# A change to a kernel

A Trainium2 kernel in raw Bass. Each change is traced through the code before it is run; then its result is given, and at the end why.

## The inputs

From the reference program:

~~~python
kernel_name = 'mk_xattn_ffn_d1_seqx_r4_8e2e26'
~~~

The reference program's inputs, by name, type and shape:

~~~text
x: float32 [4, 512, 256]
ctx_768: float32 [4, 512, 192]
L0_xattn_Wq: float32 [256, 256]
L0_xattn_bq: float32 [256]
L0_xattn_Wk: float32 [192, 256]
L0_xattn_bk: float32 [256]
L0_xattn_Wv: float32 [192, 256]
L0_xattn_bv: float32 [256]
L0_ffn_Wr: float32 [8, 256]
L0_ffn_W1: float32 [8, 1024, 256]
L0_ffn_b1: float32 [8, 1024]
L0_ffn_W2: float32 [8, 256, 1024]
L0_ffn_b2: float32 [8, 256]
~~~

## The kernel

This version passes the check below. Parts that the changes do not touch are left out, as marked.

~~~python
import math
from contextlib import ExitStack
import concourse.bass as bass
from concourse import mybir
F32 = mybir.dt.float32
F16 = mybir.dt.float16
BF16 = mybir.dt.bfloat16
I32 = mybir.dt.int32
ALU = mybir.AluOpType
ACT = mybir.ActivationFunctionType
AX = mybir.AxisListType
P = 128
B, LQ, D = 4, 512, 256
LK, TXT = 512, 192
E, M = 8, 1024
EPS = 1e-5
LEAST = -3e38
SCALE = float(D) ** -0.5
QT = LQ // P
KT = LK // P
NT = B * QT
DC = D // P
MC = M // P
TXT2 = TXT - P
FEAT = TXT + 1
PART = [P, FEAT - P]
N = NT * P
META = 4
ROW = D + META
TR = 2 * P
REGION = TR + N
UNITS = 2 * E
RING = 4
STAGE = list(range(RING + 1)) + [(u - RING - 1) % RING for u in range(RING + 1, UNITS)]
XBUF = 3
WARM2 = 5
WARM3 = 6
MQ = MC // 4
FIRST_E = E - 1
MINI = -(-((B - 2) * LQ - FIRST_E * (P - 1)) // P)
EARLY = -(-(2 * (B - 1) * LQ - MINI * P - E * (TR - 1)) // TR)
BLOCKS = (2 * N - MINI * P - EARLY * TR + E * (P - 1)) // P
SINGLES = E - 1
PAIRS = (BLOCKS - SINGLES) // 2
LATE = PAIRS + SINGLES
SLOTS = EARLY + LATE + MINI
FIRST_LATE = MINI + EARLY
SEG = 2 * E
XB = 2
MB = 6
WARM = 14
def expert_tiles():
    pairs = list(range(EARLY + PAIRS))
    singles = list(range(EARLY + PAIRS, EARLY + LATE))
    alone = EARLY + PAIRS - SINGLES - 1
    first = list(range(EARLY + LATE, SLOTS))
    return first + pairs[:alone] + [s for both in zip(pairs[alone:-1], singles) for s in both] + pairs[-1:]
TILES = expert_tiles()
NTILES = len(TILES)
LAST = NTILES - 1
def is_pair(t):
    return TILES[t] < EARLY + PAIRS
def halves(t):
    return 2 if is_pair(t) else 1
def width(t):
    return P * halves(t)
def chunks(t):
    return MQ * 2 // halves(t)
def groups(t):
    return MC // chunks(t)
BEFORE = [sum(halves(k) for k in range(t)) for t in range(NTILES + 1)]
GROUPS = [sum(groups(k) for k in range(t)) for t in range(NTILES + 1)]
def projection_order():
    def steps(name, b, count):
        return [(name, b, k) for k in range(count)]
# ... lines 76 to 88 left out
def taken_by_vector(use):
    return use[0] in ("rank", "sum", "qb") or use[0:2] == ("v", 0)
def build(nc, x, ctxT, WqT, bq, WkT, WvB, WrT, W1T, b1, W2T, b2, rows, out):
    uses = projection_order()
    with ExitStack() as ctx:
        def psum(name, shape, dt=F32):
            return ctx.enter_context(nc.psum_tensor(name, shape, dt))
        def sem(name):
            return ctx.enter_context(nc.semaphore(name))
        def sb(name, shape, dt=F32, scope=ctx):
            return scope.enter_context(nc.sbuf_tensor(name, shape, dt))
# ... lines 100 to 104 left out
        before = sb("before", [P, P], BF16)
# ... lines 106 to 126 left out
        power = sb("power", [P, UNITS, 2], I32)
        up = sb("up", [P, UNITS, 2], I32)
        down = sb("down", [P, UNITS, 2], I32)
        undo = sb("undo", [P, E])
# ... lines 131 to 172 left out
        def sa(name, shape, dt=F32):
            return sb(name, shape, dt, attn)
        staged = sa("staged", [P, RING, DC * M])
# ... lines 176 to 196 left out
        def sm(name, shape, dt=F32):
            return sb(name, shape, dt, moe)
        gh = sm("gh", [P, 2, MC, TR], F16)
        b2_sb = sm("b2_sb", [P, E, D])
        y1 = sm("y1", [P, 2, D])
# ... lines 202 to 257 left out
        high_ready = sem("high_ready")
        low_ready = sem("low_ready")
        chain = sem("chain")
        tables_ready = sem("tables_ready")
# ... lines 262 to 266 left out
        h_full = sem("h_full")
        g_ready = sem("g_ready")
        gs_ready = sem("gs_ready")
        y_full = sem("y_full")
        y_ready = sem("y_ready")
        g_high = sem("g_high")
        y_biased = sem("y_biased")
        gated = sem("gated")
        warmed = sem("warmed")
        def bank_of(*use):
            return proj[uses[use] % 2]
        def unit_tiles(u):
            e = u // 2
            return (w1h[:, e, :], w1l[:, e, :]) if u % 2 == 0 else (w2h[:, e, :], w2l[:, e, :])
        def rows_in(t):
            return 16 * (t // XB + 1)
        def metas_in(t):
            return 16 * (t // MB + 1)
        def split_of(t, m):
            return GROUPS[t] + m // chunks(t) + 1
        block = ctx.enter_context(nc.Block())
        @block.sync
        def _(sp):
            def load_unit(u):
                earlier = [k for k in range(u) if STAGE[k] == STAGE[u]]
                if earlier:
                    sp.wait_ge(low_ready, earlier[-1] + 1)
                src = W1T[u // 2] if u % 2 == 0 else W2T[u // 2]
                c = DC if u % 2 == 0 else MC
                sp.dma_start(stages[STAGE[u]].rearrange("p (c n) -> p c n", c=c),
                             src.rearrange("(c p) n -> p c n", p=P)).then_inc(staged_in[STAGE[u]], 16)
            def load_ctx(b):
                if b >= 2:
                    sp.wait_ge(s_full, QT * (b - 1))
                sp.dma_start(ctx_sb[b % 2][:, 0, :], ctxT[b, 0:P, :]).then_inc(ctx_in[b % 2], 16)
                sp.dma_start(ctx_sb[b % 2][0:TXT2, 1, :], ctxT[b, P:TXT, :]).then_inc(ctx_in[b % 2], 16)
            def load_x(b):
                if b >= XBUF:
                    sp.wait_ge(xn2_ready, b - XBUF + 1)
                    sp.wait_ge(stored, 16 * (b - XBUF + 1))
                sp.dma_start(x_sb[b % XBUF], x[b].rearrange("(t p) d -> p t d", p=P)).then_inc(x_in[b % XBUF], 16)
# ... lines 308 to 331 left out
            def load_rows(t):
                if t >= XB:
                    sp.wait_ge(h_full, GROUPS[t - XB + 1])
                if t >= MB:
                    sp.wait_ge(added, 16 * BEFORE[t - MB + 1])
                slot, wide = TILES[t], width(t)
                first = sp.value_load(row_of[0:1, slot:slot + 1], min_val=0, max_val=E * REGION - wide)
                sp.dma_start_transpose(xT[:, t % XB, :, 0:wide],
                                       rows[bass.ds(first, wide), 0:D].bitcast(F16)).then_inc(xt_in[t % XB], 16)
                sp.dma_start(xm[:, t % MB, 0:halves(t), :],
                             rows[bass.ds(first, wide), D:ROW].rearrange("(h p) d -> p h d", p=P)).then_inc(meta_in[t % MB], 16)
            sp.wait_ge(tables_ready, 1)
            sp.wait_ge(pads_set, 16 * E)
# ... lines 345 to 352 left out
            load_rows(MINI)
            sp.wait_ge(low_ready, UNITS - 1)
            sp.dma_start(b2_sb[:], b2.partition_broadcast(P)).then_inc(b2_in, 16)
            for t in range(MINI + 1, FIRST_LATE):
                load_rows(t)
            sp.wait_ge(tables_ready, 3)
            for i in range(4):
                sp.wait_ge(sent[i], 16 * QT * 2)
            for t in range(FIRST_LATE, NTILES):
                load_rows(t)
            sp.wait_ge(spare_set, 16)
# ... lines 364 to 366 left out
        def _(pool):
# ... lines 368 to 401 left out
            def rsqrt(which, b, var, done):
                pool.wait_ge(var, b + 1)
                nc.gpsimd.tensor_tensor(rstd[:, which, b * QT:(b + 1) * QT], vare[:, which, b * QT:(b + 1) * QT],
                                        half[:, b * QT:(b + 1) * QT], ALU.pow).then_inc(done, 1)
            def second_over_first(b):
                pool.wait_ge(gap_ready, b + 1)
                nc.gpsimd.tensor_tensor(ratio[:], euler[:], gap[:], ALU.pow).then_inc(ratio_ready, 1)
            def send_rows(b, k, tiles=range(QT), paced=False):
                pool.wait_ge(gate_ready, b + 1)
                pool.wait_ge(row_split, 2 * (b + 1))
                for q in tiles:
                    landing = sent[2 * (b % 2) + q % 2]
                    ahead = (k * QT + q) // 2
                    if paced and ahead:
                        pool.wait_ge(landing, 16 * (QT * (b // 2) + ahead))
                    pool.indirect_dma_start(out=rows, out_offset=bass.IndirectOffsetOnAxis(ap=place[:, b, k, q:q + 1], axis=0),
                                            in_=send[b % 2][:, q, :], in_offset=None).then_inc(landing, 16)
            rsqrt(0, 0, ln_var, ln_rstd)
            for b in range(B):
# ... lines 421 to 440 left out
            def scatter(t):
                for r in range(halves(t)):
                    pool.wait_ge(y_ready, BEFORE[t] + r + 1)
                    if r == 0:
                        pool.wait_ge(added, 16 * (BEFORE[t] + r))
                    pool.indirect_dma_start(out=out, out_offset=bass.IndirectOffsetOnAxis(
                                                ap=xm[:, t % MB, r, META - 1:META].bitcast(I32), axis=0),
                                            in_=y2[:, t % 2, r, :], in_offset=None, compute_op=ALU.add).then_inc(added, 16)
            second_over_first(B - 1)
            pool.wait_ge(stored, 16 * (B - 1))
# ... lines 451 to 457 left out
            send_rows(B - 1, 1, range(2, QT), paced=True)
            for t in range(3, FIRST_LATE):
                scatter(t)
            pool.wait_ge(stored, 16 * B)
            for t in range(FIRST_LATE, NTILES):
                scatter(t)
        @block.tensor
        def _(pe):
# ... lines 466 to 468 left out
            def begin(use):
                n = uses[use]
                if n >= 2:
                    pe.wait_ge(proj_free[n % 2], n // 2)
                return proj[n % 2]
            def taken(use):
                pe.wait_ge(proj_free[uses[use] % 2], uses[use] // 2 + 1)
            def fold():
# ... lines 477 to 489 left out
                i.then_inc(proj_full, 1)
            def values(b, chunks=range(KT)):
                if b == 0:
                    pe.wait_ge(wv_in, 32)
                    pe.wait_ge(ones_row, 2)
                pe.wait_ge(ctx_in[b % 2], 32 * (b // 2 + 1))
                for k in chunks:
                    bank = begin(("v", b, k))
                    for t in range(2):
                        i = nc.tensor.matmul(bank[:, 0:D], ctx_sb[b % 2][0:PART[t], t, k * P:(k + 1) * P],
                                             wv_sb[0:PART[t], t, :], start=(t == 0), stop=(t == 1))
                    i.then_inc(proj_full, 1)
            def turn_rows(name, b, src):
                for c in range(DC):
                    bank = begin((name, b, c))
                    for q in range(QT):
                        i = nc.tensor.transpose(bank[:, q * P:(q + 1) * P], src[:, q, c * P:(c + 1) * P], ident[:])
                    i.then_inc(proj_full, 1)
            def turn_x(b):
                if b == 0:
                    pe.wait_ge(consts, 1)
                pe.wait_ge(xn_ready, b + 1)
                turn_rows("xt", b, xn)
            def queries(b):
                if b == 0:
                    pe.wait_ge(qb_ready, 1)
                taken(("xt", b, 0))
                taken(("xt", b, 1))
                for c in range(2):
                    bank = begin(("q", b, c))
                    for t in range(DC):
                        i = nc.tensor.matmul(bank[0:PART[c], 0:LQ], a_sb[:, t, c * P:c * P + PART[c]], normT[:, t, :],
                                             start=(t == 0), stop=(t == DC - 1))
                    i.then_inc(proj_full, 1)
            def scores(b, q):
                n = QT * b + q
                if q == 0:
                    taken(("q", b, 0))
                    taken(("q", b, 1))
                if n >= 2:
                    pe.wait_ge(p_ready, n - 1)
                for c in range(DC):
                    i = nc.tensor.matmul(s_ps[n % 2][:, 0:LK], qT[0:PART[c], c, q * P:(q + 1) * P], ctx_sb[b % 2][0:PART[c], c, :],
                                         start=(c == 0), stop=(c == DC - 1))
                i.then_inc(s_full, 1)
            def turn_probs(b, q):
                n = QT * b + q
                pe.wait_ge(p_ready, n + 1)
                if n >= 2:
                    pe.wait_ge(pt_ready, n - 1)
                for k in range(KT):
                    i = nc.tensor.transpose(t_ps[n % 2][:, k * P:(k + 1) * P], probs[:, n % 2, k * P:(k + 1) * P], ident[:])
                i.then_inc(t_full, 1)
# ... lines 543 to 554 left out
            def turn_normal(b):
                pe.wait_ge(xn2_ready, b + 1)
                turn_rows("x2t", b, xn2)
            def logits(b):
                pe.wait_ge(wr_in, 16)
                bank = begin(("logits", b, 0))
                taken(("x2t", b, 0))
                taken(("x2t", b, 1))
                for q in range(QT):
                    for c in range(DC):
                        i = nc.tensor.matmul(bank[:, q * E:(q + 1) * E], normT[:, c, q * P:(q + 1) * P],
                                             wr_sb[:, c, :], start=(c == 0), stop=(c == DC - 1))
                i.then_inc(proj_full, 1)
# ... lines 568 to 580 left out
            def add_all(e):
                if e == 0:
                    pe.wait_ge(b1q_ready, 1)
                pe.wait_ge(squared, 2 * (e + 1))
                bank = begin(("sum", e, 0))
                if e == 0:
                    nc.tensor.matmul(bank[:, 2:2 + UNITS], ones32[:], sq[:, :, 1], start=True, stop=True)
                nc.tensor.matmul(bank[:, 0:2], ones32[:], sq[:, 2 * e:2 * e + 2, 0],
                                 start=True, stop=True).then_inc(proj_full, 1)
            def keep_warm(n, bank=o_ps[0]):
                for k in range(n):
                    nc.tensor.matmul(bank[:], busy[:, 0:P], busy[:], start=True, stop=True)
# ... lines 593 to 639 left out
            def hidden(t, e, piece):
                m, part = piece // 2, piece % 2
                if piece == 0:
                    pe.wait_ge(xt_in[t % XB], rows_in(t))
                group = GROUPS[t] + m // chunks(t)
                if m % chunks(t) == 0 and part == 0 and group >= 4:
                    pe.wait_ge(g_ready, group - 3)
                to = (m % chunks(t)) * width(t)
                for k in range(part * 3, part * 3 + 3):
                    w, x_at = ((w1h, 0), (w1h, DC), (w1l, 0))[k // DC]
                    c = k % DC
                    at = c * M + m * P
                    i = nc.tensor.matmul(h_ps[group % 4][:, to:to + width(t)],
                                         w[:, bass.ds(e, 1), at:at + P].rearrange("p a n -> p (a n)"),
                                         xT[:, t % XB, x_at + c, 0:width(t)],
                                         start=(k == 0), stop=(k == 3 * DC - 1))
                if m % chunks(t) == chunks(t) - 1 and part == 1:
                    i.then_inc(h_full, 1)
            def second(t, e, r, m):
                n = BEFORE[t] + r
                if m == 0 and n >= 2:
                    pe.wait_ge(y_biased, n - 1)
                if r == 0 and m % chunks(t) == 0:
                    pe.wait_ge(gs_ready, split_of(t, m))
                parts = ((gh, w2h), (gh, w2l), (gl, w2h))
                for k, (l, w) in enumerate(parts):
                    i = nc.tensor.matmul(y_ps[n % 2][:, 0:D], l[:, t % 2, m, r * P:(r + 1) * P],
                                         w[:, bass.ds(e, 1), m * D:(m + 1) * D].rearrange("p a n -> p (a n)"),
                                         start=(m == 0 and k == 0), stop=(m == MC - 1 and k == 2))
                if m == MC - 1:
                    i.then_inc(y_full, 1)
            def expert(t):
                slot = TILES[t]
                if t == 0:
                    pe.wait_ge(tables_ready, 1)
                if t == MINI:
                    pe.wait_ge(tables_ready, 2)
                return pe.value_load(expert_of[0:1, slot:slot + 1], min_val=0, max_val=E - 1)
            def firsts(t, e, s):
                if t == 0:
                    pe.wait_ge(low_ready, 2 * FIRST_E - 1)
                if t == MINI:
                    pe.wait_ge(low_ready, UNITS - 1)
                for piece in range(2 * s * chunks(t), 2 * (s + 1) * chunks(t)):
                    hidden(t, e, piece)
            def seconds(t, e, r, s):
                if t == 0:
                    pe.wait_ge(low_ready, 2 * FIRST_E)
                if t == MINI:
                    pe.wait_ge(low_ready, UNITS)
                for m in range(s * chunks(t), (s + 1) * chunks(t)):
                    second(t, e, r, m)
            b = B - 1
# ... lines 693 to 728 left out
            for t in range(MINI, LAST - 1):
                if t + 1 == FIRST_LATE:
                    pe.wait_ge(tables_ready, 3)
                then = expert(t + 1)
# ... lines 733 to 750 left out
        def _(act):
            act.dma_start(bq_sb[:], bq).then_inc(b_in, 16)
            act.dma_start(b1_sb[:], b1).then_inc(b_in, 16)
            def take(use, out_ap, in_ap, bias=None, scale=1.0):
                n = uses[use]
                if taken_by_vector(use):
                    return
                act.wait_ge(proj_full, n + 1)
                if bias is None:
                    nc.scalar.activation(out_ap, in_ap, ACT.Copy, scale=scale).then_inc(proj_free[n % 2], 1)
                else:
                    nc.scalar.activation(out_ap, in_ap, ACT.Identity, bias=bias, scale=scale).then_inc(proj_free[n % 2], 1)
            def soft(b, q):
                n = QT * b + q
                act.wait_ge(max_ready, n + 1)
                if n >= 2:
                    act.wait_ge(t_full, n - 1)
                nc.scalar.activation(probs[:, n % 2, :], s_ps[n % 2][:, 0:LK], ACT.Exp, bias=negmax[:, n:n + 1],
                                     accum_out=rowsum[:, n:n + 1]).then_inc(p_ready, 1)
            def take_turned(b, q):
                n = QT * b + q
                act.wait_ge(t_full, n + 1)
                if n >= 2:
                    act.wait_ge(o_full, n - 1)
                nc.scalar.activation(probsT[:, n % 2, :, :].rearrange("p a b -> p (a b)"), t_ps[n % 2][:],
                                     ACT.Copy).then_inc(pt_ready, 1)
            def square(u):
                if u == UNITS - 1:
                    act.wait_ge(xn_ready, B)
                    act.wait_ge(proj_full, uses["xt", B - 1, 1] + 1)
                if u == 0:
                    act.wait_ge(consts, 1)
                act.wait_ge(staged_in[STAGE[u]], 16 * STAGE[0:u + 1].count(STAGE[u]))
                nc.scalar.activation(unit_tiles(u)[u < UNITS - 1].bitcast(BF16), stages[STAGE[u]], ACT.Square,
                                     accum_out=sq[:, u, 0:1]).then_inc(squared, 1)
            def high(u):
                if u == UNITS - 2:
                    act.wait_ge(stored, 16 * (B - 1))
                act.wait_ge(scale_ready, u // 2 + 1)
                nc.scalar.activation(unit_tiles(u)[0], stages[STAGE[u]], ACT.Copy,
                                     scale=up[:, u, 0:1].bitcast(F32)).then_inc(high_ready, 1)
            def folded():
                for c in range(DC):
                    take(("a", 0, c), a_sb[:, c, 0:FEAT], bank_of("a", 0, c)[:, 0:FEAT])
            def value(b, k):
                take(("v", b, k), v_sb[:, k, :], bank_of("v", b, k)[:, 0:D])
            def query(b, c):
                if b == 0:
                    act.wait_ge(qb_ready, 1)
                take(("q", b, c), qT[0:PART[c], c, :], bank_of("q", b, c)[0:PART[c], 0:LQ],
                     bias=qb_sb[0:PART[c], c:c + 1], scale=SCALE)
            def turned_rows(name, b):
                for c in range(DC):
                    take((name, b, c), normT[:, c, :], bank_of(name, b, c)[:])
            def store(b):
                act.wait_ge(x2_ready, QT * (b + 1))
                if b:
                    act.wait_ge(stored, 16 * b)
                act.dma_start(out[b * LQ:(b + 1) * LQ, :].rearrange("(t p) d -> p t d", p=P),
                              x_sb[b % XBUF]).then_inc(stored, 16)
            def take_logits(b):
                take(("logits", b, 0), lg[:].rearrange("p a b -> p (a b)"), bank_of("logits", b, 0)[:, 0:QT * E])
# ... lines 813 to 840 left out
            value(b + 1, 2)
            value(b + 1, 3)
            square(u + 5)
            store(b)
            for b in range(1, B - 1):
                u = QT * b
                soft(b, 0)
                turned_rows("x2t", b - 1)
                soft(b, 1)
                take_turned(b, 0)
                take_logits(b - 1)
                soft(b, 2)
                high(u)
                take_turned(b, 1)
                square(u + 2)
                turned_rows("xt", b + 1)
                high(u + 1)
                soft(b, 3)
                take_turned(b, 2)
                query(b + 1, 0)
                square(u + 3)
                query(b + 1, 1)
                take_turned(b, 3)
                square(u + 4)
                high(u + 2)
                value(b + 1, 0)
                value(b + 1, 1)
                high(u + 3)
                store(b)
                value(b + 1, 2)
                value(b + 1, 3)
                square(u + 5)
            def load_gelu():
                nc.scalar.activation(warm[:, 1:2], warm[:, 0:1], ACT.Gelu).then_inc(warmed, 1)
            def expert(t):
                slot = TILES[t]
                if t == 0:
                    act.wait_ge(down_ready, 1)
                    act.wait_ge(tables_ready, 1)
                if t == MINI:
                    act.wait_ge(tables_ready, 2)
                return act.value_load(expert_of[0:1, slot:slot + 1], min_val=0, max_val=E - 1)
            def gelu(t, s, e):
                group = GROUPS[t] + s
                if group == 0:
                    act.wait_ge(warmed, 1)
                act.wait_ge(h_full, group + 1)
                if t:
                    act.wait_ge(gs_ready, split_of(t - 1, (s + 1) * chunks(t) - 1))
                for m in range(s * chunks(t), (s + 1) * chunks(t)):
                    at = (m % chunks(t)) * width(t)
                    i = nc.scalar.activation(g[:, m, 0:width(t)], h_ps[group % 4][:, at:at + width(t)], ACT.Gelu,
                                             bias=b1_sb[:, bass.ds(e, 1), m:m + 1].rearrange("p a n -> p (a n)"),
                                             scale=down[:, bass.ds(e * 2, 1), 0:1].rearrange("p a n -> p (a n)").bitcast(F32))
                i.then_inc(g_ready, 1)
            b = B - 1
            u = QT * b
            soft(b, 0)
            soft(b, 1)
            turned_rows("x2t", b - 1)
            square(u + 2)
            take_logits(b - 1)
            take_turned(b, 0)
            soft(b, 2)
            take_turned(b, 1)
            high(u)
            take_turned(b, 2)
            soft(b, 3)
            square(u + 3)
            high(u + 1)
            take_turned(b, 3)
            high(u + 2)
            e0 = expert(0)
            e1 = expert(1)
            load_gelu()
            gelu(0, 0, e0)
            gelu(0, 1, e0)
            gelu(1, 0, e1)
            turned_rows("x2t", b)
            high(u + 3)
            store(b)
            take_logits(b)
            gelu(1, 1, e1)
            for t in range(MINI, NTILES):
                if t == FIRST_LATE:
                    act.wait_ge(tables_ready, 3)
                e = expert(t)
                for s in range(groups(t)):
                    gelu(t, s, e)
        @block.vector
        def _(dve):
            links = [0]
            at = {}
            def mark(name, ins):
                links[0] += 1
                ins.then_inc(chain, 1)
                at[name] = links[0]
            def after(name):
                dve.wait_ge(chain, at[name])
            def link(ins):
                links[0] += 1
                ins.then_inc(chain, 1)
                dve.wait_ge(chain, links[0])
            def set_out():
                dve.wait_ge(b_in, 32)
                dve.wait_ge(consts, 1)
                link(nc.vector.tensor_tensor(b1q[:], b1_sb[:], b1_sb[:], ALU.mult))
                link(nc.vector.tensor_scalar(b1q[:], b1q[:], 4.0, None, ALU.mult))
                nc.vector.tensor_reduce(sq[:].rearrange("p (e k) c -> p e k c", k=2)[:, :, 0, 1], b1q[:], AX.X,
                                        ALU.add).then_inc(b1q_ready, 1)
                nc.vector.tensor_copy(rest2[:], base[:])
                link(nc.vector.tensor_copy(nextrow[:, 0, :], base[:]))
            def query_bias():
                n = uses["qb", 0, 0]
                dve.wait_ge(proj_full, n + 1)
                nc.vector.tensor_scalar(qb_sb[:, 0:1], proj[n % 2][:, 0:1], SCALE, None, ALU.mult).then_inc(qb_ready, 1)
                nc.vector.tensor_scalar(qb_sb[0:PART[1], 1:2], proj[n % 2][0:PART[1], 1:2], SCALE, None,
                                        ALU.mult).then_inc(proj_free[n % 2], 1)
            def first_value(k):
                n = uses["v", 0, k]
                dve.wait_ge(proj_full, n + 1)
                nc.vector.tensor_copy(v_sb[:, k, :], proj[n % 2][:, 0:D]).then_inc(proj_free[n % 2], 1)
            def aggregate(which, b):
                dve.wait_ge((stats1_ready, stats2_ready)[which], QT * (b + 1))
                for q in range(QT):
                    i = nc.vector.bn_aggr(mv[:, which, QT * b + q, :], stats[:, which, QT * b + q, :])
                mark("moments", i)
            def add_eps(which, b):
                after("moments")
                tiles = slice(QT * b, QT * (b + 1))
                nc.vector.tensor_scalar(vare[:, which, tiles], mv[:, which, tiles, 1], EPS, None,
                                        ALU.add).then_inc((ln_var, ln2_var)[which], 1)
            def normal(which, b, q, dst, src):
                n = QT * b + q
                return nc.vector.tensor_scalar(dst, src, mv[:, which, n, 0:1], rstd[:, which, n:n + 1],
                                               ALU.subtract, ALU.mult)
            def ln1_moment(b, q):
                if q == 0:
                    dve.wait_ge(x_in[b % XBUF], 16 * (b // XBUF + 1))
                nc.vector.bn_stats(stats[:, 0, QT * b + q, :], x_sb[b % XBUF][:, q, :]).then_inc(stats1_ready, 1)
            def ln1_apply(b, q):
                if q == 0:
                    dve.wait_ge(ln_rstd, b + 1)
                    if b:
                        dve.wait_ge(proj_full, uses["xt", b - 1, 1] + 1)
                i = normal(0, b, q, xn[:, q, :], x_sb[b % XBUF][:, q, :])
                if q == QT - 1:
                    i.then_inc(xn_ready, 1)
            def ln2_apply(b):
                dve.wait_ge(ln2_rstd, b + 1)
                if b:
                    dve.wait_ge(proj_full, uses["x2t", b - 1, 1] + 1)
                    dve.wait_ge(row_split, 2 * b)
                for q in range(QT):
                    i = normal(1, b, q, xn2[:, q, :], x_sb[b % XBUF][:, q, :])
                i.then_inc(xn2_ready, 1)
            def halves_of(b):
                return (send[b % 2][:, :, k * (D // 2):(k + 1) * (D // 2)].bitcast(F16) for k in range(2))
            def rows_high(b):
                dve.wait_ge(xn2_ready, b + 1)
                if b >= 2:
                    for i in range(2):
                        dve.wait_ge(sent[2 * (b % 2) + i], 16 * QT * (b // 2))
                if b == 0:
                    dve.wait_ge(pads_set, 16 * E)
                    dve.wait_ge(spare_set, 16)
                high, rest = halves_of(b)
                nc.vector.tensor_copy(high, xn2[:]).then_inc(row_split, 1)
            def rows_low(b):
                dve.wait_ge(row_split, 2 * b + 1)
                high, rest = halves_of(b)
                nc.vector.tensor_tensor(rest, xn2[:], high, ALU.subtract).then_inc(row_split, 1)
            def row_max(b, q):
                n = QT * b + q
                dve.wait_ge(s_full, n + 1)
                nc.vector.tensor_reduce(negmax[:, n:n + 1], s_ps[n % 2][:, 0:LK], AX.X, ALU.max,
                                        negate=True).then_inc(max_ready, 1)
            def invert(b, q):
                n = QT * b + q
                dve.wait_ge(p_ready, n + 1)
                nc.vector.reciprocal(rowinv[:, n:n + 1], rowsum[:, n:n + 1]).then_inc(inv_ready, 1)
            def residual(b, q):
                n = QT * b + q
                dve.wait_ge(inv_ready, n + 1)
                dve.wait_ge(o_full, n + 1)
                nc.vector.scalar_tensor_tensor(out=x_sb[b % XBUF][:, q, :], in0=o_ps[n % 2][:, 0:D], scalar=rowinv[:, n:n + 1],
                                               in1=x_sb[b % XBUF][:, q, :], op0=ALU.mult, op1=ALU.add).then_inc(x2_ready, 1)
            def ln2_moment(b, q):
                n = QT * b + q
                dve.wait_ge(x2_ready, n + 1)
                nc.vector.bn_stats(stats[:, 1, n, :], x_sb[b % XBUF][:, q, :]).then_inc(stats2_ready, 1)
            def scale_bounds(e):
                n = uses["sum", e, 0]
                both = slice(2 * e, 2 * e + 2)
                sums = proj[n % 2][:, 0:2]
                dve.wait_ge(proj_full, n + 1)
# ... lines 1037 to 1042 left out
            def scale_power(e):
                n = uses["sum", e, 0]
                both = slice(2 * e, 2 * e + 2)
                dve.wait_ge(proj_free[n % 2], n // 2 + 1)
                mark("power", nc.vector.tensor_scalar(power[:, both, :], bound[:, both, :].bitcast(I32), 24, None,
                                                      ALU.logical_shift_right))
            def scale_up(e):
                both = slice(2 * e, 2 * e + 2)
                after("power")
                nc.vector.tensor_scalar(up[:, both, :], power[:, both, :], -2.0 ** 23, 205 * 2.0 ** 23, ALU.mult,
                                        ALU.add).then_inc(scale_ready, 1)
            def scales_down():
                after("power")
                nc.vector.tensor_scalar(down[:], power[:], 2.0 ** 23, 49 * 2.0 ** 23, ALU.mult, ALU.add).then_inc(down_ready, 1)
            def scales_undo():
                dve.wait_ge(down_ready, 1)
                pairs_of = down[:].bitcast(F32).rearrange("p (e k) c -> p e k c", k=2)
                nc.vector.tensor_tensor(undo[:], pairs_of[:, :, 0, 1], pairs_of[:, :, 1, 0], ALU.mult).then_inc(down_ready, 1)
            def low(u, k):
                dve.wait_ge(high_ready, u + 1)
                hi, lo = unit_tiles(u)
                n = slice(k * M, (k + 1) * M)
                i = nc.vector.scalar_tensor_tensor(out=lo[:, n], in0=stages[STAGE[u]][:, n], scalar=up[:, u, 0:1].bitcast(F32),
                                                   in1=hi[:, n], op0=ALU.mult, op1=ALU.subtract)
                if k:
                    i.then_inc(low_ready, 1)
            def wide(a):
                return a.unsqueeze(2).to_broadcast([P, QT, E])
            first_one, second_one = picks[:, 0], picks[:, 1]
            def extra(b):
                return send[b % 2][:, :, D:ROW]
            def route_top(b):
                n = uses["logits", b, 0]
                dve.wait_ge(proj_free[n % 2], n // 2 + 1)
                mark("top", nc.vector.tensor_reduce(top[:], lg[:], AX.X, ALU.max))
            def route_less(b):
                after("top")
                mark("less_top", nc.vector.tensor_tensor(less_top[:], lg[:], wide(top[:]), ALU.subtract))
            def route_first_at(b):
                after("less_top")
                mark("first_at", nc.vector.scalar_tensor_tensor(out=first_at[:], in0=less_top[:], scalar=0.0, in1=rank8[:],
                                                                op0=ALU.is_equal, op1=ALU.mult))
            def route_first8(b):
                after("first_at")
                mark("first8", nc.vector.tensor_reduce(extra(b)[:, :, 2], first_at[:], AX.X, ALU.max))
            def route_first_one(b):
                after("first8")
                mark("first_one", nc.vector.tensor_tensor(first_one, rank8[:], wide(extra(b)[:, :, 2]), ALU.is_equal))
            def route_others(b):
                after("first_one")
                mark("others", nc.vector.scalar_tensor_tensor(out=others[:], in0=first_one, scalar=LEAST,
                                                              in1=less_top[:], op0=ALU.mult, op1=ALU.add))
            def route_gap(b):
                after("others")
                nc.vector.tensor_reduce(gap[:], others[:], AX.X, ALU.max).then_inc(gap_ready, 1)
            def route_second_at(b):
                dve.wait_ge(gap_ready, b + 1)
                mark("second_at", nc.vector.tensor_tensor(second_at[:], others[:], wide(gap[:]), ALU.is_equal))
            def route_second_rank(b):
                after("second_at")
                mark("second_rank", nc.vector.tensor_tensor(second_rank[:], second_at[:], rank8[:], ALU.mult))
            def route_second8(b):
                after("second_rank")
                mark("second8", nc.vector.tensor_reduce(second8[:], second_rank[:], AX.X, ALU.max))
            def route_second_one(b):
                after("second8")
                mark("second_one", nc.vector.tensor_tensor(second_one, rank8[:], wide(second8[:]), ALU.is_equal))
            def route_chosen(b):
                after("second_one")
                nc.vector.tensor_tensor(chosen[:], first_one, second_one, ALU.add).then_inc(chosen_ready, 1)
# ... lines 1113 to 1125 left out
            def gate_sum(b):
                nc.vector.tensor_copy(extra(b)[:, :, 3].bitcast(I32), token[:, QT * b:QT * (b + 1)])
                dve.wait_ge(ratio_ready, b + 1)
                mark("exp_sum", nc.vector.tensor_scalar(exp_sum[:], ratio[:], 1.0, None, ALU.add))
            def gate_first(b):
                after("exp_sum")
                mark("gate_first", nc.vector.reciprocal(extra(b)[:, :, 0], exp_sum[:]))
            def gate_second(b):
                after("gate_first")
                nc.vector.tensor_tensor(extra(b)[:, :, 1], ratio[:], extra(b)[:, :, 0], ALU.mult)
            def place_next(b):
                n = uses["rank", b, 0]
                bank = proj[n % 2]
                dve.wait_ge(proj_full, n + 1)
                ahead = nextrow[:, b, :].unsqueeze(1).to_broadcast([P, QT, E])
                mark("next_at", nc.vector.tensor_tensor(next_at[:], bank[:, 0:QT * E].rearrange("p (q e) -> p q e", e=E),
                                                        ahead, ALU.add))
                nc.vector.tensor_tensor(nextrow[:, b + 1, :], bank[:, QT * E:QT * E + E], nextrow[:, b, :],
                                        ALU.add).then_inc(proj_free[n % 2], 1)
            def place_picks(b):
                after("next_at")
                nc.vector.tensor_tensor(place_of[:, 0], next_at[:], first_one, ALU.mult)
                mark("place_of", nc.vector.tensor_tensor(place_of[:, 1], next_at[:], second_one, ALU.mult))
            def place_sums(b):
                after("place_of")
                nc.vector.tensor_reduce(place[:, b, :, :], place_of[:], AX.X, ALU.max).then_inc(gate_ready, 1)
            def per_slot(a, n, k):
                return a.unsqueeze(2).to_broadcast([P, n, k])
            def per_part(a, n, k):
                return a.unsqueeze(1).to_broadcast([P, n, k])
            first = slice(0, FIRST_E)
            first_slots = slice(EARLY + LATE, SLOTS)
            def counted(b):
                n = uses["rank", b, 0]
                dve.wait_ge(proj_free[n % 2], n // 2 + 1)
            def first_have():
                counted(B - 3)
                mark("have", nc.vector.tensor_tensor(have[:, first], nextrow[:, B - 2, first], base[:, first], ALU.subtract))
            def first_units():
                after("have")
                mark("whole", nc.vector.tensor_scalar(whole[:, first], have[:, first], P.bit_length() - 1, None,
                                                      ALU.logical_shift_right))
            def first_float():
                after("whole")
                mark("whole_f", nc.vector.tensor_copy(whole_f[:, first], whole[:, first]))
            def first_scan():
                after("whole_f")
                mark("last_whole", nc.vector.tensor_tensor_scan(last_whole[:, first], whole_f[:, first], none[:, first], 0.0,
                                                                ALU.add, ALU.add))
            def first_begin():
                after("last_whole")
                nc.vector.tensor_tensor(early_hot[:, 0:MINI, first], per_slot(slot_no[:, 0:MINI], MINI, FIRST_E),
                                        per_part(last_whole[:, first], MINI, FIRST_E), ALU.is_ge)
                mark("first_whole", nc.vector.tensor_tensor(first_whole[:, first], last_whole[:, first], whole_f[:, first],
                                                            ALU.subtract))
            def first_expert():
                after("first_whole")
                nc.vector.tensor_scalar(left[:, first], first_whole[:, first], -1.0, float(MINI), ALU.mult, ALU.add)
                nc.vector.scalar_tensor_tensor(out=start_row[:, first], in0=first_whole[:, first], scalar=-float(P),
                                               in1=base[:, first], op0=ALU.mult, op1=ALU.add)
                mark("early_expert", nc.vector.tensor_reduce(early_expert[:, 0:MINI], early_hot[:, 0:MINI, first], AX.X, ALU.add))
            def first_hot():
                after("early_expert")
                nc.vector.scalar_tensor_tensor(out=took[:, first], in0=left[:, first], scalar=0.0, in1=whole_f[:, first],
                                               op0=ALU.max, op1=ALU.min)
                nc.vector.tensor_copy(expert_of[:, first_slots], early_expert[:, 0:MINI])
                nc.vector.tensor_scalar(rank_of[:, first_slots], early_expert[:, 0:MINI], -1.0, float(E), ALU.mult, ALU.add)
                mark("early_hot", nc.vector.tensor_tensor(early_hot[:, 0:MINI, first],
                                                          per_slot(early_expert[:, 0:MINI], MINI, FIRST_E),
                                                          per_part(expert_no[:, first], MINI, FIRST_E), ALU.is_equal))
            def first_rows():
                after("early_hot")
                nc.vector.scalar_tensor_tensor(out=rest2[:, first], in0=took[:, first], scalar=float(P), in1=base[:, first],
                                               op0=ALU.mult, op1=ALU.add)
                mark("early_row", nc.vector.tensor_tensor(early_row[:, 0:MINI, first], early_hot[:, 0:MINI, first],
                                                          per_part(start_row[:, first], MINI, FIRST_E), ALU.mult))
            def first_at_row():
                after("early_row")
                mark("early_at", nc.vector.tensor_reduce(early_at[:, 0:MINI], early_row[:, 0:MINI, first], AX.X, ALU.add))
            def first_done():
                after("early_at")
                nc.vector.scalar_tensor_tensor(out=row_of[:, first_slots], in0=slot_no[:, 0:MINI], scalar=float(P),
                                               in1=early_at[:, 0:MINI], op0=ALU.mult, op1=ALU.add).then_inc(tables_ready, 1)
            def early_have():
                counted(B - 2)
                after("early_row")
                mark("have", nc.vector.tensor_tensor(have[:], nextrow[:, B - 1, :], rest2[:], ALU.subtract))
            def early_units():
                after("have")
                mark("whole", nc.vector.tensor_scalar(whole[:], have[:], TR.bit_length() - 1, None, ALU.logical_shift_right))
            def early_float():
                after("whole")
                mark("whole_f", nc.vector.tensor_copy(whole_f[:], whole[:]))
            def early_scan():
                after("whole_f")
                mark("last_whole", nc.vector.tensor_tensor_scan(last_whole[:], whole_f[:], none[:, 0:E], 0.0, ALU.add, ALU.add))
            def early_begin():
                after("last_whole")
                nc.vector.tensor_tensor(early_hot[:], per_slot(slot_no[:], EARLY, E), per_part(last_whole[:], EARLY, E), ALU.is_ge)
                mark("first_whole", nc.vector.tensor_tensor(first_whole[:], last_whole[:], whole_f[:], ALU.subtract))
            def early_experts():
                after("first_whole")
                nc.vector.tensor_scalar(left[:], first_whole[:], -1.0, float(EARLY), ALU.mult, ALU.add)
                nc.vector.scalar_tensor_tensor(out=start_row[:], in0=first_whole[:], scalar=-float(TR), in1=rest2[:],
                                               op0=ALU.mult, op1=ALU.add)
                mark("early_expert", nc.vector.tensor_reduce(early_expert[:], early_hot[:], AX.X, ALU.add))
            def early_hots():
                after("early_expert")
                nc.vector.scalar_tensor_tensor(out=took[:], in0=left[:], scalar=0.0, in1=whole_f[:], op0=ALU.max, op1=ALU.min)
                nc.vector.tensor_copy(expert_of[:, 0:EARLY], early_expert[:])
                nc.vector.tensor_scalar(rank_of[:, 0:EARLY], early_expert[:], -1.0, float(E), ALU.mult, ALU.add)
                mark("early_hot", nc.vector.tensor_tensor(early_hot[:], per_slot(early_expert[:], EARLY, E),
                                                          per_part(expert_no[:], EARLY, E), ALU.is_equal))
            def early_rows():
                after("early_hot")
                nc.vector.scalar_tensor_tensor(out=rest[:], in0=took[:], scalar=float(TR), in1=rest2[:], op0=ALU.mult, op1=ALU.add)
                mark("early_row", nc.vector.tensor_tensor(early_row[:], early_hot[:], per_part(start_row[:], EARLY, E), ALU.mult))
            def early_ats():
                after("early_row")
                mark("early_at", nc.vector.tensor_reduce(early_at[:], early_row[:], AX.X, ALU.add))
            def early_done():
                after("early_at")
                nc.vector.tensor_tensor(row_of[:, 0:EARLY], early_at[:], slot_row[:], ALU.add).then_inc(tables_ready, 1)
            def late_table():
                end = nextrow[:, B, :]
                link(nc.vector.scalar_tensor_tensor(out=have[:], in0=end, scalar=float(P - 1), in1=rest[:],
                                                    op0=ALU.add, op1=ALU.subtract))
                nc.vector.tensor_scalar(units[:], have[:], P.bit_length() - 1, None, ALU.logical_shift_right)
                link(nc.vector.tensor_scalar(pairs[:], have[:], P.bit_length(), None, ALU.logical_shift_right))
                nc.vector.tensor_copy(odd[:], units[:])
                link(nc.vector.tensor_scalar(lens[:, 0:E], pairs[:], 2.0, None, ALU.mult))
                nc.vector.tensor_reduce(pair_sum[:], lens[:, 0:E], AX.X, ALU.add)
                link(nc.vector.tensor_tensor(lens[:, E:SEG], odd[:], lens[:, 0:E], ALU.subtract))
                nc.vector.tensor_scalar(pair_sum[:], pair_sum[:], 0.5, None, ALU.mult)
                link(nc.vector.tensor_tensor_scan(last_seg[:], lens[:], none[:], 0.0, ALU.add, ALU.add))
                link(nc.vector.tensor_tensor(first_seg[:], last_seg[:], lens[:], ALU.subtract))
# ... lines 1262 to 1268 left out
                nc.vector.scalar_tensor_tensor(out=seg_row[:, E:SEG], in0=odd[:], scalar=float(P), in1=rest[:],
                                               op0=ALU.mult, op1=ALU.add)
                link(nc.vector.tensor_scalar(late_seg[:], late_seg[:], float(SEG - 1), None, ALU.min))
            def late_rows():
                end = nextrow[:, B, :]
# ... lines 1274 to 1289 left out
            def ln1_moments(b):
                for q in range(QT):
                    ln1_moment(b, q)
                aggregate(0, b)
                add_eps(0, b)
            def ln1_applied(b):
                for q in range(QT):
                    ln1_apply(b, q)
# ... lines 1298 to 1358 left out
                scale_up(2 * b)
                route_top(b - 1)
                low(u - 1, 1)
                route_less(b - 1)
                ln1_apply(b + 1, 0)
                ln1_apply(b + 1, 1)
                route_first_at(b - 1)
                ln1_apply(b + 1, 2)
                route_first8(b - 1)
                ln1_apply(b + 1, 3)
                route_first_one(b - 1)
                route_others(b - 1)
                low(u, 0)
                route_gap(b - 1)
                row_max(b, 3)
                invert(b, 1)
                invert(b, 2)
                route_second_at(b - 1)
                low(u, 1)
                residual(b, 0)
                route_second_rank(b - 1)
                rows_low(b - 1)
                route_second8(b - 1)
                residual(b, 1)
                route_second_one(b - 1)
                low(u + 1, 0)
                route_chosen(b - 1)
                ln2_moment(b, 0)
                gate_sum(b - 1)
                low(u + 1, 1)
                gate_first(b - 1)
                place_next(b - 1)
                ln2_moment(b, 1)
                gate_second(b - 1)
                place_picks(b - 1)
                place_sums(b - 1)
                invert(b, 3)
                scale_bounds(2 * b + 1)
                scale_power(2 * b + 1)
                scale_up(2 * b + 1)
                residual(b, 2)
                ln2_moment(b, 2)
                residual(b, 3)
                ln2_moment(b, 3)
                aggregate(1, b)
                add_eps(1, b)
                low(u + 2, 0)
                low(u + 2, 1)
                ln2_apply(b)
            def split(t, s, e):
                if t == 0:
                    dve.wait_ge(low_ready, 2 * FIRST_E)
                dve.wait_ge(g_ready, GROUPS[t] + s + 1)
                m, n = slice(s * chunks(t), (s + 1) * chunks(t)), slice(0, width(t))
                by = up[:, bass.ds(e * 2, 1), 1:2].rearrange("p a n -> p (a n)").bitcast(F32)
                nc.vector.tensor_scalar(gh[:, t % 2, m, n], g[:, m, n], by, None, ALU.mult).then_inc(g_high, 1)
                dve.wait_ge(g_high, GROUPS[t] + s + 1)
                nc.vector.scalar_tensor_tensor(out=gl[:, t % 2, m, n], in0=g[:, m, n], scalar=by, in1=gh[:, t % 2, m, n],
                                               op0=ALU.mult, op1=ALU.subtract).then_inc(gs_ready, 1)
            def gate(t):
                dve.wait_ge(meta_in[t % MB], metas_in(t))
                slot, n = TILES[t], slice(0, halves(t))
                rank = rank_of[:, slot:slot + 1]
                first, second, choice = (xm[:, t % MB, n, c] for c in range(3))
                nc.vector.scalar_tensor_tensor(out=gates[:, 0, n], in0=choice, scalar=rank, in1=first,
                                               op0=ALU.is_equal, op1=ALU.mult)
                link(nc.vector.scalar_tensor_tensor(out=gates[:, 1, n], in0=choice, scalar=rank, in1=second,
                                                    op0=ALU.not_equal, op1=ALU.mult))
                link(nc.vector.tensor_tensor(gates[:, 2, n], gates[:, 0, n], gates[:, 1, n], ALU.add))
                nc.vector.scalar_tensor_tensor(out=gates[:, 3, n], in0=lane[:, n], scalar=again[:, slot:slot + 1],
                                               in1=gates[:, 2, n], op0=ALU.is_ge, op1=ALU.mult).then_inc(gated, 1)
            def result(t, r, e):
                if t == 0:
                    dve.wait_ge(b2_in, 16)
                    dve.wait_ge(down_ready, 2)
                    dve.wait_ge(low_ready, UNITS)
                if t >= 2 and r == 0:
                    dve.wait_ge(added, 16 * BEFORE[t - 1])
                if r == 0:
                    dve.wait_ge(gated, t + 1)
                dve.wait_ge(y_full, BEFORE[t] + r + 1)
                nc.vector.scalar_tensor_tensor(out=y1[:, r, :], in0=y_ps[(BEFORE[t] + r) % 2][:, 0:D], scalar=undo[:, bass.ds(e, 1)],
                                               in1=b2_sb[:, bass.ds(e, 1), :].rearrange("p a n -> p (a n)"),
                                               op0=ALU.mult, op1=ALU.add).then_inc(y_biased, 1)
                dve.wait_ge(y_biased, BEFORE[t] + r + 1)
                nc.vector.tensor_scalar(y2[:, t % 2, r, :], y1[:, r, :], gates[:, 3, r:r + 1], None,
                                        ALU.mult).then_inc(y_ready, 1)
            def expert(t):
                slot = TILES[t]
                if t == 0:
                    dve.wait_ge(tables_ready, 1)
                if t == MINI:
                    dve.wait_ge(tables_ready, 2)
                return dve.value_load(expert_of[0:1, slot:slot + 1], min_val=0, max_val=E - 1)
            b = B - 1
            u = QT * b
            first_have()
            row_max(b, 0)
            first_units()
            row_max(b, 1)
            first_float()
            low(u - 1, 0)
            low(u - 1, 1)
            first_scan()
            scale_bounds(2 * b)
            row_max(b, 2)
            first_begin()
            rows_high(b - 1)
            first_expert()
            route_top(b - 1)
            scale_power(2 * b)
# ... lines 1470 to 1567 left out
            for t in range(MINI, LAST - 1):
                if t > MINI:
                    result(t - 1, halves(t - 1) - 1, before)
                if t + 1 == FIRST_LATE:
                    dve.wait_ge(tables_ready, 3)
                then = expert(t + 1)
# ... lines 1574 to 1594 left out
def kernel(x, ctx_768, L0_xattn_Wq, L0_xattn_bq, L0_xattn_Wk, L0_xattn_bk, L0_xattn_Wv, L0_xattn_bv,
# ... lines 1596 to 1599 left out
    def lay(a, *axes):
        a = np.asarray(a)
        return np.ascontiguousarray(a.transpose(*axes) if axes else a)
    arrays = {
# ... lines 1604 to 1606 left out
        "bq": lay(np.asarray(L0_xattn_bq).reshape(DC, P), 1, 0),
        "WkT": lay(np.concatenate([np.asarray(L0_xattn_Wk), np.asarray(L0_xattn_bk)[None]]), 1, 0),
        "WvB": lay(np.concatenate([np.asarray(L0_xattn_Wv), np.asarray(L0_xattn_bv)[None]])),
        "WrT": lay(L0_ffn_Wr, 1, 0),
        "W1T": lay(L0_ffn_W1, 0, 2, 1),
# ... lines 1612 to 1616 left out
    args = [nc.dram_tensor(n, a.shape, mybir.dt.from_np(a.dtype), kind="ExternalInput").ap() for n, a in arrays.items()]
    out = nc.dram_tensor("out", (N + TR, D), F32, kind="ExternalOutput").ap()
    rows = nc.dram_tensor("rows", (E * REGION, ROW), F32).ap()
# ... lines 1620 to 1623 left out
~~~

## The check

Each version is built for the chip and then run in the instruction-level simulator with its race detector on. The run must end, and the outputs must be finite and agree with the reference within bounds. A version can fail by a data race, a semaphore race, a deadlock, NaN or inf, wrong values, a read of memory that it has not written, or a refusal by the build. The simulator fills memory that was never written with NaN and refuses most reads of bytes that still belong to an earlier tile.

## Change 1, to the kernel above

~~~diff
--- before.py
+++ after.py
@@ -893,6 +893,13 @@
                                              bias=b1_sb[:, bass.ds(e, 1), m:m + 1].rearrange("p a n -> p (a n)"),
                                              scale=down[:, bass.ds(e * 2, 1), 0:1].rearrange("p a n -> p (a n)").bitcast(F32))
                 i.then_inc(g_ready, 1)
+                if t < FIRST_LATE:
+                    if group == 0:
+                        act.wait_ge(low_ready, 2 * FIRST_E)
+                    act.wait_ge(g_ready, group + 1)
+                    m, n = slice(s * chunks(t), (s + 1) * chunks(t)), slice(0, width(t))
+                    by = up[:, bass.ds(e * 2, 1), 1:2].rearrange("p a n -> p (a n)").bitcast(F32)
+                    nc.scalar.activation(gh[:, t % 2, m, n], g[:, m, n], ACT.Copy, scale=by).then_inc(g_high, 1)
             b = B - 1
             u = QT * b
             soft(b, 0)
@@ -1411,7 +1418,8 @@
                 dve.wait_ge(g_ready, GROUPS[t] + s + 1)
                 m, n = slice(s * chunks(t), (s + 1) * chunks(t)), slice(0, width(t))
                 by = up[:, bass.ds(e * 2, 1), 1:2].rearrange("p a n -> p (a n)").bitcast(F32)
-                nc.vector.tensor_scalar(gh[:, t % 2, m, n], g[:, m, n], by, None, ALU.mult).then_inc(g_high, 1)
+                if t >= FIRST_LATE:
+                    nc.vector.tensor_scalar(gh[:, t % 2, m, n], g[:, m, n], by, None, ALU.mult).then_inc(g_high, 1)
                 dve.wait_ge(g_high, GROUPS[t] + s + 1)
                 nc.vector.scalar_tensor_tensor(out=gl[:, t % 2, m, n], in0=g[:, m, n], scalar=by, in1=gh[:, t % 2, m, n],
                                                op0=ALU.mult, op1=ALU.subtract).then_inc(gs_ready, 1)
~~~

### Trace

1. Hunk 1, in Scalar's `gelu`: for `t < FIRST_LATE`, adds waits on `low_ready` (group 0) and `g_ready`, then a Copy from `g` to `gh[:, t % 2, m, n]` scaled by `up[.., 1:2]`, incrementing `g_high`. Hunk 2, in Vector's `split`: keeps the `gh` write and its `g_high` increment only for `t >= FIRST_LATE`; the waits and the `gl` write stay.

2. Numbers. MINI = ceil((1024 - 889)/128) = 2. EARLY = ceil((3072 - 256 - 2040)/256) = 4, so FIRST_LATE = 6. BLOCKS = 29, SINGLES = 7, PAIRS = 11, NTILES = 24. Tiles 0 and 1 have 2 groups of 4 chunks, 128 wide; tiles 2 to 5 have 4 groups of 2 chunks, 256 wide. GROUPS[2] = 4, GROUPS[6] = 20.

3. Does the `g_high` count match across the handover? Scalar adds one per group 0..19. Vector waits 1 at (0,0), 5 at (2,0), 20 at (5,3). At (6,0) Vector increments and waits 21. It has already passed `wait_ge(g_high, 20)`, so no Vector increment can fill in for a Scalar one. At the last tile each wait again follows Vector's own increment. Counts are exact and ordered.

4. Is the Copy's read of `g` ordered after the Gelu write? `i.then_inc(g_ready, 1)` sits on the last Gelu of the group, and `act.wait_ge(g_ready, group + 1)` follows. Only Scalar increments `g_ready`, and its Gelus finish in queue order, so the value covers the whole group.

5. May a later Gelu overwrite `g` too early? gelu(1,0) waits `gs_ready` for tile 0's chunk 3, value 1. That follows Vector's `gl` write, which follows `g_high` 1, which follows the Copy. In the middle, gelu(3,2) waits for tile 2's chunk 5, group 6, value 7. Both readers are covered.

6. What memory lies under `gh`? It takes 2*8*256*2 = 8192 bytes per partition in the moe scope, while `staged`, first in the attn scope, has stages of 2*1024*4 = 8192 bytes. If both scopes start at one address, `gh` lies on stage 0. STAGE gives 13 -> 0, 14 -> 1, 15 -> 2, so unit 13 is the last user of stage 0. `low(13, 1)` raises `low_ready` to 14, and the new wait is `2 * FIRST_E` = 14, before the first `gh` write. Scalar's own `square(13)` and `high(13)` are earlier. The exact placement is among lines left out.

7. Can that wait block for ever? `low(13)` needs `high(13)`, which Scalar issues (`high(u + 1)`, u = 12) before `expert(0)`. Vector's split(0,0) waits for 14 itself, so `low(13)` precedes every split in its queue. gelu(1,0) already depended on it through `gs_ready`, with only gelu(0,1) between, and nothing before split(0,0) needs group 1. `high(15)`, issued after gelu(1,0), is not required for 14. No cycle.

8. Is `up` complete for any expert? `high(14)` waits `scale_ready` 8 on Scalar before tile 0, and `scale_up` increments once per expert. All 16 entries are written. The operand is `[P, 1]` fp32 by bitcast, as `high` uses with Copy; `bass.ds(e * 2, 1)` stays within 16 units.

9. Values: up is a power of two by construction, so Scalar's fp32 multiply and the fp16 output give the high half that `gl` subtracts. Any rounding difference would land in `gl`, which reads the actual `gh`. Shapes [P,4,128] and [P,2,256] match on both sides.

10. Does the tensor engine see `gh` before reading? `second` waits `gs_ready`, raised after Vector's `g_high` wait. The Scalar write is covered transitively.

11. Write after read of `gh`: tile t reuses the slot of t-2. Vector had waited `y_full` in `result`; Scalar waits only `h_full` and `gs_ready` of t-1. The latter covers Vector's reads of tile t-2. For the matmuls, `h_full` of (t, s) must follow seconds(t-2). The printed tensor loop takes `then = expert(t + 1)` in iteration t, one tile ahead, with no deferred previous tile before it, unlike Vector's `result(t - 1, ..., before)`. Firsts(3) then fall in iteration 2 and firsts(5) in iteration 4, after the iterations of tiles 1 and 3. The Trainium skill's TensorE page states that MATMULs complete in program order, so `h_full` would cover the earlier reads. The loop body and the prologue placing seconds(0) against firsts(2) are left out; this is the open point.

12. Nothing printed yields a fault. Riskiest access: Scalar's `gh` write for tiles 2 to 5 against the matmuls of t-2, closed by `act.wait_ge(h_full, group + 1)` if the tensor queue keeps its one-tile lead. A data race there is the alternative; the forecast is a pass.

Verdict before the run: it passes the check (chance of passing: 80 in 100).

### Result

The version passed the check. It also gave the right result on a Trainium2 chip.

## Why change 1 passed

A near version failed with a data race:

~~~text
RaceCondition: Single-core race (core 0)
WRITE(gh) without proper synchronization with prior op READ(staged) which is DVE instruction #304, but this WRITE is only synchronized with DVE instructions through #298.
Prior Instruction I-10804 : DVE TensorScalarPtr wait:S[high_ready]>=14 out=[dt.float16@w2l_set+12288:[[16384, 128], [1, 1024]]] in=[dt.float32@staged_set:[[8192, 128], [1, 1024]], dt.float32@up_set+26:[[32, 128], [1, 1]], dt.float16@w2h_set+12288:[[16384, 128], [1, 1024]]] op0=AluOpType.mult reverse0=False op1=AluOpType.subtract reverse1=False apply_transpose=False is_tensor_scalar_addr=False is_scalar_tensor_tensor=True is_tensor_tensor_scan=False negate_second_output=False 
[cut]
~~~

From that version to this one:

~~~diff
--- before.py
+++ after.py
@@ -895,4 +895,6 @@
                 i.then_inc(g_ready, 1)
                 if t < FIRST_LATE:
+                    if group == 0:
+                        act.wait_ge(low_ready, 2 * FIRST_E)
                     act.wait_ge(g_ready, group + 1)
                     m, n = slice(s * chunks(t), (s + 1) * chunks(t)), slice(0, width(t))
~~~

The risk is Scalar's first `gh` write landing on bytes that Vector still reads under another name. `gh` holds 2*8*256*2 = 8192 bytes per partition, the same as one 2048-element fp32 stage of `staged`, and the message shows the two buffers overlap.

In the passing kernel Vector wrote `gh` itself, behind `dve.wait_ge(low_ready, 2 * FIRST_E)` in `split`. Moving the write to Scalar leaves that wait on the wrong engine. The new `act.wait_ge(low_ready, 2 * FIRST_E)`, value 14, restores the order: unit 13 is the last user of stage 0, and `low(13, 1)` raises `low_ready` to 14.

The near version lacked only this wait. Its message names DVE #304 with `wait:S[high_ready]>=14`, `up_set+26` and `staged_set` at offset 0. That is `low(13, 0)` reading stage 0, while the write was ordered only through #298. Scalar's own `g_ready` wait orders nothing on Vector.

The deciding rule comes from the message: the checker demands synchronization between a write and another engine's earlier read of the same bytes. The overview page agrees that engines synchronize only through semaphores and calls unsynchronized access to the same memory a real hazard. The near version on a chip: not run.

The trace in hindsight. The forecast was right. Step 6 decided it: `gh` over stage 0, unit 13 as last user, and the wait of 14 before the first write. The near message settles its open doubt about placement.

Step 11 is false in "after the iterations of tiles 1 and 3": the printed loop `for t in range(MINI, LAST - 1)` starts at t = 2, so tile 1 has no iteration there. Its order against firsts(3), like seconds(0) against firsts(2), lies in left-out lines. Step 11 rested on those lines. The race detector's pass settles that for the checker, and step 12 named this reuse rather than the `staged` overlap as riskiest. The counts in steps 2, 3, 5, 6 and 8 recompute as stated.

To carry over. When the first write to a buffer that reuses another buffer's bytes moves to a different engine, check that the wait for the old buffer's last reader moves with it; a wait on the producer of the new data does not cover it unless that producer's completion also shows that reader complete.
